# A change to a kernel

A Trainium2 kernel in raw Bass. Each change is traced through the code before it is run; then its result is given, and at the end why.

## The kernel

This version passes the check below. Parts that the changes do not touch are left out, as marked.

~~~python
from contextlib import ExitStack
import numpy as np
import concourse.bass as bass
from concourse import mybir
F32 = mybir.dt.float32
BF16 = mybir.dt.bfloat16
I32 = mybir.dt.int32
ALU = mybir.AluOpType
ACT = mybir.ActivationFunctionType
AX = mybir.AxisListType
NODES, H, EDGES, HEADS, LAT = 1250, 512, 20000, 4, 128
P = 125
NT = NODES // P
KT = H // 128
EC = EDGES // P
BUCKETS = NT * NT
CAP = 256
SLOTS = BUCKETS * CAP
CHUNKS = SLOTS // 128
BASES = 30
LN_EPS = 1e-5
NEG = -3.0e38
SLOPE = 0.2
RGCN0, RGCN1, CONV0, CONV1, SAGE0, SAGE1, SAGE2, GAT = range(8)
LAYERS = [RGCN0, RGCN1, CONV0, CONV1, SAGE0, SAGE1, SAGE2]
def is_rgcn(l):
    return l in (RGCN0, RGCN1)
def is_conv(l):
    return l in (CONV0, CONV1)
def is_sage(l):
    return l in (SAGE0, SAGE1, SAGE2)
def act_groups(l):
    return 3 if is_rgcn(l) else 1
def vec_groups(l):
    return 0 if l == GAT else 1
def build(nc, a, out):
    ctx = ExitStack()
    with ctx:
        def sb(name, shape, dt=F32):
            return ctx.enter_context(nc.sbuf_tensor(name, shape, dt))
        def sem(name):
            return ctx.enter_context(nc.semaphore(name))
        def scratch(name, shape, dt):
            return nc.dram_tensor(name, shape, dt, kind="Internal").ap()
# ... lines 45 to 54 left out
        big = sb("big", [128, 12500 + NT * H])
        adj = big[:, 0:12500].bitcast(BF16).rearrange("p (r k n) -> p r k n", r=2, k=NT)
# ... lines 57 to 65 left out
        stage_w = h_all[:, 0:5, :].rearrange("p a b -> p (a b)")[:, 0:2500].rearrange("p (n k c) -> p n k c", n=2, k=NT)
# ... lines 67 to 79 left out
        table = edges[:, 800:1600].rearrange("p (j f) -> p j f", f=4)
        iota4 = edges[:, 0:256].bitcast(BF16).rearrange("p (c j) -> p c j", j=4)
        node_bf = edges[:, 1600:1800].bitcast(BF16).rearrange("p (v j) -> p v j", v=2)
        coef_bf = edges[:, 1800:2200].bitcast(BF16).rearrange("p (v j) -> p v j", v=4)
# ... lines 84 to 112 left out
        ps = ctx.enter_context(nc.psum_tensor("ps", [128, 8, 512], F32))
# ... lines 114 to 139 left out
        basis2_used = sem("basis2_used")
        sum_moved = sem("sum_moved")
# ... lines 142 to 157 left out
        zact_mm = sem("zact_mm")
        zact_out = sem("zact_out")
        zvec_mm = sem("zvec_mm")
        zvec_out = sem("zvec_out")
        split_done = sem("split_done")
        agg_mm = sem("agg_mm")
        agg_out = sem("agg_out")
        x_stored = [sem(f"x_stored{n}") for n in range(2)]
        hin_stored = sem("hin_stored")
        hot_ready = sem("hot_ready")
        hot_used = sem("hot_used")
        pair_act = sem("pair_act")
        pair_vec = sem("pair_vec")
        stage_out = [sem(f"stage_out{n}") for n in range(2)]
        typed_stored = sem("typed_stored")
        count_in = sem("count_in")
        slab_in = [sem(f"slab_in{n}") for n in range(4)]
        deg_mm = sem("deg_mm")
        deg_out = sem("deg_out")
        gat_in = sem("gat_in")
        a_in = sem("a_in")
        score_w_ready = sem("score_w_ready")
# ... lines 180 to 198 left out
        gat_typed = sem("gat_typed")
        def pair_hot(m):
            def view(flat, floats):
                return flat[:, floats].bitcast(BF16).rearrange("p (v c j) -> p v c j", c=128, j=4)
            work_flat = work[:, :, :].rearrange("p a b -> p (a b)")
            if m % 3 < 2:
                hots = view(work_flat, slice(1536 * (m % 3), 1536 * (m % 3 + 1)))
                return [hots[:, v] for v in range(6)], hots[:, 0:2], hots[:, 2:6]
            nodes = view(h_all[:, :, :].rearrange("p a b -> p (a b)"), slice(8 * H, 9 * H))
            coefs = view(work_flat, slice(3072, 4096))
            return [nodes[:, v] for v in range(2)] + [coefs[:, v] for v in range(4)], nodes, coefs
        def slab(n):
            return big[0:P, 6250 + 1250 * (n % 4):6250 + 1250 * (n % 4) + 1250]
# ... lines 212 to 216 left out
        def hT_tile(g):
            return hT[:, g % 2] if g < NT * GAT else hT_gat[:, g - NT * GAT]
# ... lines 219 to 231 left out
        before = rk[0:P, 1860:1960]
# ... lines 233 to 242 left out
        TOP_AT, TOP_ROWS_AT = 5, 8
        def vector_neg(i):
            return i >= (HEADS - 2) * NT and i % 2 == 1
        def top_bank(h):
            return 7 if h % 2 == 0 else 3
        block = ctx.enter_context(nc.Block())
        def overflowed(eng):
            eng.wait_ge(overflow_ready, 1)
            return eng.value_load(overflow[0:1, 0:1], min_val=0, max_val=1)
        def rest_tiles_before(l):
            return NT * sum(not is_conv(m) for m in range(l))
        def rest_before(l):
            n = NT * sum(2 if is_rgcn(m) else 1 if is_sage(m) else 0 for m in range(l))
            return n + (NT if l > SAGE0 else 0)
        def rows(ap2d, t):
            return ap2d[t * P:(t + 1) * P, :]
        def z_before(l, kind):
            return NT * sum(kind(m) for m in range(l))
        def agg_before(l):
            return NT * l
        def splits_before(l):
            return NT * sum(2 if is_rgcn(m) else 1 if is_sage(m) else 0 for m in range(l))
        def loads_before(l):
            return sum(4 if is_rgcn(m) or m == GAT else 3 for m in range(l))
        def wait_tiles(eng, n):
            if n <= NT * GAT:
                eng.wait_ge(zvec_mm, n)
            else:
                eng.wait_ge(zact_mm, z_before(GAT, act_groups) + n - NT * GAT)
        FIRST_BASIS2 = 38
        BEFORE_Z = 16
        EARLY = BEFORE_Z + 3 * NT
        FIRST_STD = 46
        NBAS = 2 * BASES
        @block.sync
        def _(sp):
# ... lines 279 to 282 left out
            def load_basis2(n):
                b, kh = divmod(n, 2)
                buffers = 4 if n < EARLY else 2
                if n >= buffers:
                    sp.wait_ge(basis2_used, n - buffers + 1)
                sp.dma_start(early_ring[:, n % 4] if n < EARLY else basis2_ring[:, n % 2],
                             a["L0_gnn_basis2"][b].rearrange("(k p) f -> p k f", p=128)[:, 2 * kh:2 * kh + 2, :]
                             ).then_inc(basis2_in[n % 4], 16)
# ... lines 291 to 307 left out
            with sp.If(general == 0):
                sp.dma_start(table, table_d.rearrange("(p j) f -> p j f", p=128)).then_inc(table_in, 16)
                for qd in range(NT):
                    sp.wait_ge(pair_act, 5 * (qd + 1))
                    sp.dma_start(weight_d[qd], stage_w[0:P, qd % 2].rearrange("p k c -> p (k c)")).then_inc(stage_out[qd % 2], 16)
                    sp.dma_start(count_d[:, qd, :], stage_c[0:P, qd % 2].rearrange("p k c -> p (k c)")).then_inc(stage_out[qd % 2], 16)
                for n in range(2):
                    sp.wait_ge(stage_out[n], 16 * NT)
            with sp.Else():
                for n, name in enumerate(("src", "dst", "edge_type_2")):
                    sp.dma_start(raw_in[:, n * EC:(n + 1) * EC].bitcast(I32), a[name].rearrange("(p c) -> p c", p=P)).then_inc(raw_ready, 16)
                sp.dma_start(raw_in[:, 3 * EC:], a["edge_weight"].rearrange("(p c) -> p c", p=P)).then_inc(raw_ready, 16)
                with sp.Fori(0, NT) as qd:
                    sp.wait_ge(pair_vec, 5 * qd + 6)
                    sp.dma_start(weight_d[bass.ds(qd, 1)].rearrange("o p n -> p (o n)"), stage_w[0:P, 0].rearrange("p k c -> p (k c)")).then_inc(row_stored, 16)
                    sp.dma_start(total_d[:, bass.ds(qd, 1), :].rearrange("p o n -> p (o n)"), stage_w[0:P, 1].rearrange("p k c -> p (k c)")).then_inc(row_stored, 16)
                    sp.dma_start(count_d[:, bass.ds(qd, 1), :].rearrange("p o n -> p (o n)"), stage_c[0:P, 0].rearrange("p k c -> p (k c)")).then_inc(row_stored, 16)
                    sp.dma_start(count_rest_d[:, bass.ds(qd, 1), :].rearrange("p o n -> p (o n)"), stage_c[0:P, 1].rearrange("p k c -> p (k c)")).then_inc(row_stored, 16)
                    for r in range(2):
                        sp.dma_start(typed_rest_d[:, r, bass.ds(qd, 1), :].rearrange("p o n -> p (o n)"), rest_row[:, r, :]).then_inc(row_stored, 16)
                sp.wait_ge(row_stored, 96 * NT)
            def load_rests(l, src):
                wait_tiles(sp, NT * (l + 1))
                rels = 2 if is_rgcn(l) else 1
                for n in range(NT * rels if l != SAGE0 else 2 * NT):
                    t, r = divmod(n % NT if l == SAGE0 else n, rels)
                    if rest_before(l) + n:
                        sp.wait_ge(rest_used, rest_before(l) + n)
                    sp.dma_start(rest_slab, src(r, t)).then_inc(rest_in, 16)
            def typed_rest(r, t):
                return typed_rest_d[:, r, :, t * P:(t + 1) * P]
            def count_rest(r, t):
                return count_rest_d[:, t, :].rearrange("p (k c) -> p k c", k=NT)
            sp.wait_ge(pair_vec, NT * NT // 2)
            sp.dma_start(typed_d, adj[0:P]).then_inc(typed_stored, 16)
            with sp.If(general != 0):
                load_rests(RGCN0, typed_rest)
            for n in range(EARLY, NBAS):
                load_basis2(n)
            with sp.If(general != 0):
                load_rests(RGCN1, typed_rest)
            for l in (CONV0, CONV1):
                for t in range(NT):
                    n = (l - CONV0) * NT + t
                    if n == 0:
                        sp.wait_ge(agg_mm, agg_before(CONV0))
                        sp.wait_ge(typed_stored, 16)
                        sp.dma_start(adj[0:P, 0], count_d).then_inc(count_in, 16)
                    if n >= 4:
                        sp.wait_ge(agg_mm, agg_before(CONV0) + n - 3)
                    sp.dma_start(slab(n), weight_d[t]).then_inc(slab_in[n % 4], 16)
            sp.dma_start(type1_in, typed_d[:, 1]).then_inc(typed_in, 16)
            sp.wait_ge(agg_mm, agg_before(SAGE0))
            sp.dma_start(adj[0:P, 1], typed_d[:, 0]).then_inc(typed_in, 16)
            with sp.If(general != 0):
                for l in (SAGE0, SAGE1, SAGE2):
# ... lines 364 to 369 left out
            def load_head_rows(h):
                sp.wait_ge(top_row, h + 1)
                sp.dma_start(rows_d[1].rearrange("(v h) (t c) -> h v t c", v=2, t=NT)[h], top_rows[:, h % 2, :]).then_inc(rows_stored, 16)
                sp.wait_ge(rows_stored, 16 * (h + 2))
                if h >= 2:
                    sp.wait_ge(expd, NT * (h - 1))
                for v in range(2):
                    sp.dma_start(head_rows[:, h % 2, v, :], rows_d[1, 4 * v + h].partition_broadcast(128)).then_inc(headrow_in[h % 2], 16)
# ... lines 378 to 393 left out
        def _(pool):
# ... lines 395 to 401 left out
            pool.iota(iota_c[:, :], [[1, 128]], base=0, channel_multiplier=0,
                      allow_small_or_imprecise_dtypes=True).then_inc(const_ready, 1)
            pool.memset(table, -1.0).then_inc(pool_step, 1)
            pool.wait_ge(pool_step, 3)
            pool.affine_select(out=ident[:, :], in_=ident[:, :], compare_op=ALU.not_equal, fill=1.0,
                               base=0, pattern=[[-1, 128]], channel_multiplier=1).then_inc(const_ready, 1)
            pool.affine_select(out=tri[:, :], in_=tri[:, :], compare_op=ALU.is_gt, fill=0.0,
                               base=0, pattern=[[1, 128]], channel_multiplier=-1).then_inc(const_ready, 1)
            pool.dma_start(table_d.rearrange("(p j) f -> p j f", p=128), table).then_inc(table_clear, 16)
            def load_layer(l):
                if is_rgcn(l):
# ... lines 413 to 431 left out
            def load_x(q, src):
                if q >= 2:
                    pool.wait_ge(x_ready, q - 1)
                    pool.wait_ge(x_stored[q % 2], 16 * ((q - 2) // 2 + 1))
                pool.dma_start(xin[0:P, q % 2], src).then_inc(x_in[q % 2], 16)
# ... lines 437 to 457 left out
                    def load(t):
                        load_x(NT * blk + t, rows(a["x"] if blk == 0 else x_d[blk - 1], t))
                        if l == CONV1:
                            pool.dma_start(hin[0:P, t % 2], rows(hin_d, t)).then_inc(hin_in[t % 2], 16)
# ... lines 462 to 480 left out
        def _(pe):
            pe.wait_ge(const_ready, 6)
            def prefix_product():
                pe.wait_ge(totals_ready, 1)
                pe.matmul(ps[0:P, 4, 0:BUCKETS], lhsT=tri[0:P, 0:P], rhs=totals, start=True, stop=True)
                pe.matmul(ps[:, 4, 128:128 + BUCKETS], lhsT=ones_f[0:P, :], rhs=totals, start=True, stop=True).then_inc(prefix_ready, 1)
# ... lines 487 to 499 left out
            def transpose_tile(l, t):
                g = NT * l + t
                pe.wait_ge(h_ready, g + 1)
                if g >= 2:
                    pe.wait_ge(hT_ready, g - 1)
                for k in range(KT):
                    last = pe.transpose(ps[:, g % 2, k * P:(k + 1) * P], h_all[0:P, t, k * 128:(k + 1) * 128], ident[0:P, 0:P])
                last.then_inc(transposed, 1)
            def product(bank, l, t, w):
                g = NT * l + t
                for k in range(KT):
                    last = pe.matmul(bank, lhsT=hT_tile(g)[:, k, :], rhs=w(k), start=(k == 0), stop=(k == KT - 1))
                return last
            def act_bank(q):
                if q >= 2:
                    pe.wait_ge(zact_out, q - 1)
                return ps[0:P, 2 + q % 2, :]
            def vec_bank(q):
                if q >= 2:
                    pe.wait_ge(zvec_out, q - 1)
                return ps[0:P, 4 + q % 2, :]
# ... lines 521 to 534 left out
            def weight_products(l):
                pe.wait_ge(weights_in, 16 * loads_before(l + 1))
                if l == RGCN0:
                    pe.wait_ge(combined_out, 2)
                if l == RGCN1:
                    pe.wait_ge(w2_ready, 1)
                transpose_tile(l, 0)
                if l == GAT:
                    for t in range(NT):
                        if t + 1 < NT:
                            transpose_tile(l, t + 1)
                        pe.wait_ge(hT_ready, NT * l + t + 1)
                        node_scores(t)
                for t in range(NT):
                    if l != GAT:
                        if t + 1 < NT:
                            transpose_tile(l, t + 1)
                        pe.wait_ge(hT_ready, NT * l + t + 1)
                    qa = z_before(l, act_groups) + act_groups(l) * t
                    if is_rgcn(l):
                        product(act_bank(qa)[:, 0:2], l, t, lambda k: gate_w[:, l % 2, k, :]).then_inc(zact_mm, 1)
                        for r in range(2):
                            product(act_bank(qa + 1 + r), l, t, lambda k: wts[:, r, k, :]).then_inc(zact_mm, 1)
                    else:
                        last = product(act_bank(qa), l, t, lambda k: wts[:, 0, k, :])
                        last.then_inc(zact_mm, 1)
                    if l != GAT:
                        qv = z_before(l, vec_groups) + t
                        last = product(vec_bank(qv), l, t, lambda k: wts[:, 2, k, :])
                        last.then_inc(zvec_mm, 1)
            def aggregate(l):
                if is_rgcn(l) or is_sage(l):
                    pe.wait_ge(split_done, splits_before(l + 1))
                else:
                    pe.wait_ge(zact_out, z_before(l + 1, act_groups))
                if l == SAGE0:
                    pe.wait_ge(deg_out, 1)
                if not is_conv(l):
                    with pe.If(general != 0):
                        rels = 2 if is_rgcn(l) else 1
                        if l:
                            pe.wait_ge(agg_out, agg_before(l))
                        first = rest_before(l) + (NT if l == SAGE0 else 0)
                        for t in range(NT):
                            if rest_tiles_before(l) + t:
                                pe.wait_ge(rest_out, rest_tiles_before(l) + t)
                            for r in range(rels):
                                pe.wait_ge(rest_in, 16 * (first + t * rels + r + 1))
                                for k in range(NT):
                                    for s in range(3):
                                        last = pe.matmul(ps[0:P, 6, :], lhsT=rest_slab[:, k, :], rhs=parts[0:P, r, s, k, :],
                                                         start=(r == 0 and k == 0 and s == 0),
                                                         stop=(r == rels - 1 and k == NT - 1 and s == 2))
                                last.then_inc(rest_used, 1)
                        pe.wait_ge(rest_out, rest_tiles_before(l) + NT)
                for t in range(NT):
                    g = NT * l + t
                    if g >= 2:
                        pe.wait_ge(agg_out, g - 1)
                    bank = ps[0:P, 6 + g % 2, :]
                    if is_conv(l):
                        n = (l - CONV0) * NT + t
                        pe.wait_ge(slab_in[n % 4], 16 * (n // 4 + 1))
                        for k in range(NT):
                            last = pe.matmul(bank, lhsT=slab(n)[:, k * P:(k + 1) * P], rhs=zfull[0:P, k, :],
                                             start=(k == 0), stop=(k == NT - 1))
                    else:
                        rels = 2 if is_rgcn(l) else 1
                        for r in range(rels):
                            for k in range(NT):
                                lhsT = adj[0:P, r, k, t * P:(t + 1) * P] if is_rgcn(l) else adj[0:P, 0, t, k * P:(k + 1) * P]
                                for s in range(3):
                                    last = pe.matmul(bank, lhsT=lhsT, rhs=parts[0:P, r, s, k, :],
                                                     start=(r == 0 and k == 0 and s == 0),
                                                     stop=(r == rels - 1 and k == NT - 1 and s == 2))
                    last.then_inc(agg_mm, 1)
            weight_products(RGCN0)
            pe.wait_ge(zact_out, z_before(RGCN1, act_groups))
            pe.wait_ge(zvec_out, z_before(RGCN1, vec_groups))
            general = overflowed(pe)
            with pe.If(general == 0):
                for m in range(BUCKETS // 2):
                    pe.wait_ge(hot_ready, m + 1)
                    if m >= 4:
                        pe.wait_ge(pair_act, m - 3)
                        pe.wait_ge(pair_vec, m - 3)
                    hots = pair_hot(m)[0]
                    for b in range(2):
                        for v, (left, right) in enumerate(((1, (0,)), (5, (0,)), (0, (1,)), (0, (2, 3, 4)))):
                            for j in range(2):
                                for i, rr in enumerate(right):
                                    last = pe.matmul(ps[:, 2 * (m % 4) + b, v * P:(v + 1) * P], lhsT=hots[left][:, :, 2 * b + j],
                                                     rhs=hots[rr][:, 0:P, 2 * b + j], start=(j == 0 and i == 0),
                                                     stop=(j == 1 and i == len(right) - 1))
                    last.then_inc(hot_used, 1)
                pe.wait_ge(pair_act, BUCKETS // 2)
                pe.wait_ge(pair_vec, BUCKETS // 2)
            with pe.Else():
                with pe.Fori(0, NT) as qd:
                    with pe.Fori(0, NT // 2) as qp:
                        pe.wait_ge(pair_vec, 5 * qd + qp + 1)
                        for bb in range(2):
                            def chunk(c, first, last_one):
                                pe.wait_ge(chunk_hot, (10 * qd + 2 * qp + bb) * EC + c + 2)
                                for v, (left, right) in enumerate((((1, 0), (0,)), ((0, 5), (0,)), ((0, 0), (1,)), ((0, 0), (2, 3, 4)))):
                                    for rr in right:
                                        last = pe.matmul(ps[:, bb, v * P:(v + 1) * P], lhsT=onehots[0:P, left[0], left[1], :],
                                                         rhs=onehots[0:P, 0, rr, 0:P], start=first and v == 0,
                                                         stop=last_one, skip_group_check=True)
                                last.then_inc(chunk_used, 1)
                            chunk(0, True, False)
                            with pe.Fori(1, EC - 1) as c:
                                chunk(c, False, False)
                            chunk(EC - 1, False, True)
                pe.wait_ge(pair_vec, BUCKETS // 2 + 1)
            aggregate(RGCN0)
            for l in LAYERS[1:]:
                weight_products(l)
                if l == SAGE0:
                    pe.wait_ge(count_in, 16)
                    pe.wait_ge(agg_out, agg_before(SAGE0))
                    for t in range(NT):
                        for k in range(NT):
                            last = pe.matmul(ps[0:P, 6, t:t + 1], lhsT=adj[0:P, 0, t, k * P:(k + 1) * P], rhs=ones_bf[0:P, 0:1],
# ... lines 659 to 669 left out
            def transpose_tops(h):
                pe.wait_ge(top_ready, h + 1)
                pe.transpose(ps[0:2 * NT, top_bank(h), 256:256 + P], score2[0:P, h].rearrange("p v t -> p (v t)"),
                             ident[0:P, 0:P]).then_inc(top_transposed, 1)
# ... lines 674 to 691 left out
        def _(act):
            act.wait_ge(const_ready, 6)
            act.wait_ge(att_in, 32)
            def copy_half(kh):
                act.wait_ge(basis_used, BASES * (kh + 1))
                for r in range(2):
                    last = act.activation(wts[:, r, 2 * kh:2 * kh + 2, :], ps[:, 2 * r:2 * r + 2, :], ACT.Copy)
                last.then_inc(combined_out, 1)
            def std(q):
                act.wait_ge(var_ready, q + 1)
                act.activation(mv[0:P, 2:3], mv[0:P, 1:2], ACT.Sqrt, bias=eps[0:P, :]).then_inc(std_ready, 1)
# ... lines 703 to 716 left out
            def copy_hT(l, t):
                g = NT * l + t
                act.wait_ge(transposed, g + 1)
                if g >= 2 and l != GAT:
                    wait_tiles(act, g - 1)
                act.activation(hT_tile(g).rearrange("p k c -> p (k c)"), ps[:, g % 2, 0:KT * P], ACT.Copy).then_inc(hT_ready, 1)
            def empty_groups(l):
                s = splits_before(l)
                if l != GAT:
                    copy_hT(l, 0)
                for t in range(NT):
# ... lines 728 to 735 left out
                    for r in range(2 if is_rgcn(l) else 1):
                        act.wait_ge(zact_mm, q + 1)
                        bank = ps[0:P, 2 + q % 2, :]
                        if is_conv(l):
                            act.activation(zfull[0:P, t, :], bank, ACT.Copy).then_inc(zact_out, 1)
                        elif l == GAT:
                            act.activation(hh[0:P, t, :, 0:LAT], bank.rearrange("p (h f) -> p h f", h=HEADS), ACT.Copy).then_inc(zact_out, 1)
                        else:
                            scale = gates[0:P, t % 2, r:r + 1] if is_rgcn(l) else 1.0
                            if s >= 2:
                                act.wait_ge(split_done, s - 1)
                            act.activation(zt[0:P, s % 2], bank, ACT.Copy, scale=scale)
                            act.activation(parts[0:P, r, 0, t, :], bank, ACT.Copy, scale=scale).then_inc(zact_out, 1)
                            s += 1
                        q += 1
            empty_groups(RGCN0)
            wait_tiles(act, NT)
            act.wait_ge(basis2_used, EARLY)
            act.activation(wts[:, 0:2].rearrange("p r k f -> p (r k f)"), early_sum.rearrange("p r k f -> p (r k f)"), ACT.Copy).then_inc(sum_moved, 1)
            def empty_pair(m):
                qd, qp = divmod(m, NT // 2)
                act.wait_ge(hot_used, m + 1)
                bank = 2 * m % 8
                def blk(v):
                    return ps[0:P, bank:bank + 2, v * P:(v + 1) * P]
                act.activation(adj[0:P, 1, qd, 2 * qp * P:2 * (qp + 1) * P].rearrange("p (n c) -> p n c", n=2), blk(1), ACT.Copy)
                if qp == 0 and qd >= 2:
                    act.wait_ge(stage_out[qd % 2], 32 * (qd // 2))
                act.activation(stage_c[0:P, qd % 2, 2 * qp:2 * qp + 2, :], blk(2), ACT.Copy)
                act.activation(stage_w[0:P, qd % 2, 2 * qp:2 * qp + 2, :], blk(3), ACT.Copy).then_inc(pair_act, 1)
            general = overflowed(act)
            with act.If(general == 0):
                for m in range(BUCKETS // 2):
                    empty_pair(m)
            for l in LAYERS[1:]:
                empty_groups(l)
                if l in (RGCN1, CONV1, SAGE2):
                    blk0 = NT * (RGCN1, CONV1, SAGE2).index(l)
                    for t in range(NT):
                        std(blk0 + t)
            for t in range(NT):
                copy_hT(GAT, t)
            act.wait_ge(score_mm, NT)
            act.activation(score_rows[:, 0:8 * P].rearrange("p (n c) -> p n c", n=2), ps[0:8, 5:7, 0:4 * P], ACT.Copy)
            act.activation(score_rows[:, 8 * P:NODES], ps[0:8, 7, 0:2 * P], ACT.Copy).then_inc(score_row, 1)
            empty_groups(GAT)
            def copy_top_rows(h):
                act.wait_ge(top_transposed, h + 1)
                if h >= 2:
                    act.wait_ge(rows_stored, 16 * h)
                act.activation(top_rows[:, h % 2, :], ps[0:2 * NT, top_bank(h), 256:256 + P], ACT.Copy).then_inc(top_row, 1)
            def below_pos(i):
                h, k = divmod(i, NT)
                if k == 0:
                    act.wait_ge(headrow_in[h % 2], 32 * (h // 2 + 1))
                if i >= 3:
                    act.wait_ge(attn, i - 2)
                if not vector_neg(i):
                    act.activation(neg_t[0:P, i % 2], head_rows[0:P, h % 2, 1, :], ACT.Relu, bias=minus_slope_dst[0:P, k, h:h + 1])
                act.activation(pos_t[0:P, i % 3], head_rows[0:P, h % 2, 0, :], ACT.Relu, bias=minus_dst[0:P, k, h:h + 1]).then_inc(pos_ready, 1)
# ... lines 796 to 799 left out
            for i in range(HEADS * NT):
                act.wait_ge(below, i + 1)
                act.activation(pos_t[0:P, i % 3], pos_t[0:P, i % 3], ACT.Exp, scale=-1.0).then_inc(expd, 1)
                if i + 2 < HEADS * NT:
                    below_pos(i + 2)
# ... lines 805 to 807 left out
        def _(dve):
            steps = [0]
            def step(ins):
                steps[0] += 1
                ins.then_inc(dve_step, 1)
                dve.wait_ge(dve_step, steps[0])
# ... lines 814 to 831 left out
            step(dve.tensor_reduce(fullest[:, :], ps[:, 4, 128:128 + BUCKETS], AX.X, ALU.max))
            dve.tensor_scalar(overflow[:, :], fullest[:, :], CAP + 0.5, None, ALU.is_ge).then_inc(overflow_ready, 1)
            for b in range(BUCKETS):
                last = dve.tensor_tensor_scan(running[:, b, :], ones_bf[0:P, :], hot[:, b, :], before[:, b:b + 1], ALU.mult, ALU.add)
# ... lines 836 to 843 left out
            def norm_relu(q, xt, ht):
                step(dve.bn_stats(stats[0:P, :], xt))
                dve.bn_aggr(mv[0:P, 0:2], stats[0:P, :]).then_inc(var_ready, 1)
                dve.wait_ge(std_ready, q + 1)
                step(dve.reciprocal(mv[0:P, 3:4], mv[0:P, 2:3]))
                step(dve.tensor_scalar(ht, xt, mv[0:P, 0:1], mv[0:P, 3:4], ALU.subtract, ALU.mult))
                dve.tensor_scalar(ht, ht, 0.0, None, ALU.max).then_inc(h_ready, 1)
            def sum_basis2(n, sums):
                b, kh = divmod(n, 2)
# ... lines 853 to 879 left out
            for t in range(NT):
                dve.tensor_scalar(h_all[0:P, t], h_all[0:P, t], 0.0, None, ALU.max).then_inc(h_ready, 1)
            summed = [BEFORE_Z]
            for n in range(6, BEFORE_Z):
                sum_basis2(n, early_sum)
            def one_more(l):
                if l == RGCN0:
                    sum_basis2(summed[0], early_sum)
                    summed[0] += 1
            dve.wait_ge(node_in, 16)
            def self_terms_and_splits(l):
                s = splits_before(l)
                dve.wait_ge(weights_in, 16 * loads_before(l + 1))
                for t in range(NT):
                    q = z_before(l, act_groups) + act_groups(l) * t
                    for r in range(0 if is_conv(l) else 2 if is_rgcn(l) else 1):
                        dve.wait_ge(zact_out, q + (2 if is_rgcn(l) else 1) + r)
                        step(dve.tensor_tensor(zt[0:P, s % 2], zt[0:P, s % 2], parts[0:P, r, 0, t, :], ALU.subtract))
                        step(dve.tensor_copy(parts[0:P, r, 1, t, :], zt[0:P, s % 2]))
                        dve.tensor_tensor(parts[0:P, r, 2, t, :], zt[0:P, s % 2], parts[0:P, r, 1, t, :], ALU.subtract).then_inc(split_done, 1)
                        s += 1
                        one_more(l)
# ... lines 902 to 904 left out
                    if is_conv(l):
                        dve.scalar_tensor_tensor(selfs[0:P, t], bank, node_scale[0:P, t:t + 1], bias[0:P, l % 2, :],
                                                 ALU.mult, ALU.add).then_inc(zvec_out, 1)
                    else:
                        dve.tensor_tensor(selfs[0:P, t], bank, bias[0:P, l % 2, :], ALU.add).then_inc(zvec_out, 1)
                    one_more(l)
            def epilogue(l, t):
# ... lines 912 to 921 left out
                if l in (RGCN0, CONV0, SAGE0, SAGE1):
                    dve.tensor_scalar(h_all[0:P, t], tmp, 0.0, None, ALU.max).then_inc(h_ready, 1)
                    return
                q = NT * (RGCN1, CONV1, SAGE2).index(l) + t
# ... lines 926 to 933 left out
                norm_relu(q, x, h_all[0:P, t])
                dve.engine_nop().then_inc(x_ready, 1)
            def add_rests(l):
                if is_conv(l):
# ... lines 938 to 940 left out
                with dve.If(general != 0):
                    for t in range(NT):
                        dve.wait_ge(rest_used, first + (t + 1) * rels)
                        if is_sage(l):
                            dve.scalar_tensor_tensor(selfs[0:P, t], ps[0:P, 6, :], inv_deg[0:P, t:t + 1], selfs[0:P, t], ALU.mult, ALU.add).then_inc(rest_out, 1)
                        else:
                            dve.tensor_tensor(selfs[0:P, t], ps[0:P, 6, :], selfs[0:P, t], ALU.add).then_inc(rest_out, 1)
                    dve.wait_ge(rest_out, rest_tiles_before(l) + NT)
            self_terms_and_splits(RGCN0)
            def all_edges():
                dve.wait_ge(raw_ready, 64)
                started = [0]
                def first(ins):
                    started[0] += 1
                    ins.then_inc(raw_step, 1)
                    dve.wait_ge(raw_step, started[0])
# ... lines 957 to 962 left out
                first(dve.tensor_copy(wbf, w))
                first(dve.tensor_copy(raw_w[:, 0, :], wbf))
                first(dve.tensor_tensor(wrest, w, raw_w[:, 0, :], ALU.subtract))
                first(dve.tensor_copy(wbf, wrest))
                first(dve.tensor_copy(raw_w[:, 1, :], wbf))
                first(dve.tensor_tensor(raw_w[:, 2, :], wrest, raw_w[:, 1, :], ALU.subtract))
                per_pair = 4 + 3 * 2 + 1
                dve.engine_nop().then_inc(chunk_hot, 1)
                dve.engine_nop().then_inc(chunk_used, 1)
                dve.engine_nop().then_inc(pair_vec, 1)
                with dve.Fori(0, NT) as qd:
                    with dve.Fori(0, NT // 2) as qp:
                        done = [0]
                        def mark(ins):
                            done[0] += 1
                            ins.then_inc(raw_step, 1)
                        def wait_marks():
                            dve.wait_ge(raw_step, started[0] + (5 * qd + qp) * per_pair + done[0])
                        for bb in range(2):
                            dve.wait_ge(chunk_hot, (10 * qd + 2 * qp + bb) * EC + 1)
                            mark(dve.tensor_scalar(rel_node[:, 0, :], raw_node[:, 0, :], tile_base[:, bass.ds(2 * qp + bb, 1)], None, ALU.subtract))
                            mark(dve.tensor_scalar(rel_node[:, 1, :], raw_node[:, 1, :], tile_base[:, bass.ds(qd, 1)], None, ALU.subtract))
                            with dve.Fori(0, EC) as c:
                                wait_marks()
                                dve.wait_ge(chunk_used, (10 * qd + 2 * qp + bb) * EC + c + 1)
                                src, dst = rel_node[:, 0, bass.ds(c, 1)], rel_node[:, 1, bass.ds(c, 1)]
                                dve.tensor_scalar(onehots[0:P, 0, 0, :], iota_c[0:P, :], src, None, ALU.is_equal)
# ... lines 990 to 992 left out
                                dve.tensor_scalar(onehots[0:P, 0, 5, :], iota_c[0:P, :], dst, raw_type[:, 1, bass.ds(c, 1)], ALU.is_equal, ALU.mult)
                                dve.tensor_scalar(onehots[0:P, 1, 0, :], iota_c[0:P, :], dst, raw_type[:, 0, bass.ds(c, 1)], ALU.is_equal, ALU.mult).then_inc(chunk_hot, 1)
                        dve.wait_ge(chunk_used, (10 * qd + 2 * qp + 2) * EC + 1)
                        def blk(v):
                            return ps[0:P, 0:2, v * P:(v + 1) * P]
                        def cols(ap):
                            return ap[:, bass.ds(qp * (2 * P), 2 * P)].rearrange("p (n c) -> p n c", n=2)
                        total = cols(stage_w[0:P, 1].rearrange("p k c -> p (k c)"))
# ... lines 1001 to 1004 left out
                            else:
                                near = cols(stage_c[0:P, 0].rearrange("p k c -> p (k c)"))
                                rest = cols(stage_c[0:P, 1].rearrange("p k c -> p (k c)"))
                            mark(dve.tensor_copy(near, blk(v)))
                            wait_marks()
                            mark(dve.tensor_tensor(rest, blk(v), near, ALU.subtract))
                        mark(dve.tensor_copy(total, blk(0)))
                        wait_marks()
                        dve.tensor_tensor(total, total, blk(1), ALU.add)
                        dve.tensor_copy(cols(stage_w[0:P, 0].rearrange("p k c -> p (k c)")), blk(3)).then_inc(pair_vec, 1)
                    dve.wait_ge(row_stored, 96 * qd + 96)
            def untyped_pair(m):
                qd, qp = divmod(m, NT // 2)
                bank = 2 * m % 8
                dve.wait_ge(pair_act, m + 1)
                at = (slice(0, P), slice(None))
                cols = slice(2 * qp * P, 2 * (qp + 1) * P)
                dve.tensor_tensor(adj[0:P, 0, qd, cols].rearrange("p (n c) -> p n c", n=2), ps[0:P, bank:bank + 2, 0:P],
                                  adj[0:P, 1, qd, cols].rearrange("p (n c) -> p n c", n=2), ALU.subtract).then_inc(pair_vec, 1)
            general = overflowed(dve)
            steps_before = steps[0]
            with dve.If(general == 0):
                dve.wait_ge(table_in, 16)
                dve.tensor_copy(iota4, iota_c[:, :].unsqueeze(2).broadcast_to([128, 128, 4]))
                dve.tensor_copy(node_bf, table[:, :, 0:2].rearrange("p j v -> p v j"))
                dve.tensor_copy(coef_bf[:, 3, :], table[:, :, 2])
                wrest = ht_tmp[:, 0, 0:CHUNKS]
                step(dve.tensor_copy(coef_bf[:, 0, :], table[:, :, 3]))
                step(dve.tensor_tensor(wrest, table[:, :, 3], coef_bf[:, 0, :], ALU.subtract))
                step(dve.tensor_copy(coef_bf[:, 1, :], wrest))
                step(dve.tensor_tensor(coef_bf[:, 2, :], wrest, coef_bf[:, 1, :], ALU.subtract))
                for m in range(BUCKETS // 2):
                    if m >= 3:
                        dve.wait_ge(hot_used, m - 2)
                    of, nodes, coefs = pair_hot(m)
                    chunks = slice(4 * m, 4 * m + 4)
                    step(dve.tensor_tensor(nodes, iota4.unsqueeze(1).broadcast_to([128, 2, 128, 4]),
                                           node_bf[:, :, chunks].unsqueeze(2).broadcast_to([128, 2, 128, 4]), ALU.is_equal))
                    dve.tensor_tensor(coefs, of[1].unsqueeze(1).broadcast_to([128, 4, 128, 4]),
                                      coef_bf[:, :, chunks].unsqueeze(2).broadcast_to([128, 4, 128, 4]), ALU.mult).then_inc(hot_ready, 1)
                    if m >= 2:
                        untyped_pair(m - 2)
                untyped_pair(BUCKETS // 2 - 2)
                untyped_pair(BUCKETS // 2 - 1)
                for n in range(2):
                    dve.wait_ge(stage_out[n], 16 * NT)
            with dve.Else():
                dve.engine_nop().then_inc(dve_step, steps[0] - steps_before)
                dve.wait_ge(sum_moved, 1)
                all_edges()
            add_rests(RGCN0)
            wait_tiles(dve, NT)
            for t in range(NT):
# ... lines 1058 to 1060 left out
            dve.wait_ge(basis2_used, 2 * BASES)
            dve.engine_nop().then_inc(w2_ready, 1)
            def score_weights(n):
                v, kp = divmod(n, 2)
                if n == 0:
                    dve.wait_ge(weights_in, 16 * loads_before(GAT + 1))
                    dve.wait_ge(a_in, 32)
                prod = hin[:, :, :]
                step(dve.tensor_tensor(prod, wts[:, 0, 2 * kp:2 * kp + 2, :], a_both[:, v:v + 1, :].broadcast_to([128, 2, H]), ALU.mult))
                step(dve.tensor_reduce(score_w[:, 2 * kp:2 * kp + 2, 4 * v:4 * v + 4], prod.rearrange("p k (h f) -> p k h f", h=HEADS), AX.X, ALU.add))
                dve.engine_nop().then_inc(score_w_ready, 1)
            for l in LAYERS[1:]:
                self_terms_and_splits(l)
# ... lines 1074 to 1090 left out
                if l == SAGE1:
                    dve.wait_ge(typed_in, 32)
                    dve.tensor_tensor(adj[0:P, 1], adj[0:P, 1], type1_in, ALU.add).then_inc(gat_typed, 1)
            step(dve.tensor_scalar(adj[0:P, 0], adj[0:P, 0], 0.0, NEG, ALU.is_equal, ALU.mult))
            dve.wait_ge(score_mm, NT)
# ... lines 1096 to 1098 left out
            def head_tops(h):
                if h == 0:
                    dve.wait_ge(adrow_in, 16 * HEADS)
                for t in range(NT):
                    step(dve.tensor_tensor_reduce(max_t, adj[0:P, 0, :, t * P:(t + 1) * P], ad_rows[0:P, h, :].rearrange("p (k c) -> p k c", k=NT),
                                                  1.0, NEG, ALU.add, ALU.max, top[0:P, h, t:t + 1]))
                src = score[0:P, :, 4 + h]
                step(dve.tensor_tensor(top[0:P, h], top[0:P, h], src, ALU.add))
                step(dve.scalar_tensor_tensor(top[0:P, h], top[0:P, h], SLOPE, top[0:P, h], ALU.mult, ALU.max))
                dve.tensor_tensor(score2[0:P, h, 0], top[0:P, h], src, ALU.subtract)
                dve.scalar_tensor_tensor(score2[0:P, h, 1], src, -SLOPE, top[0:P, h], ALU.mult, ALU.add).then_inc(top_ready, 1)
            head_tops(0)
            head_tops(1)
            def finish_head(h):
                dve.wait_ge(attn_used, NT * (h + 1))
                b0 = 4 * (h % 2)
                den = ps[0:P, b0:b0 + 3, 0:3 * (LAT + 1)].rearrange("p n (c f) -> p n c f", c=3)[:, :, :, LAT]
                step(dve.tensor_scalar(rden[0:P, 0:9].rearrange("p (n c) -> p n c", n=3), den, 1e-30, None, ALU.max))
                step(dve.tensor_scalar(rden[0:P, 9:10], ps[0:P, b0 + 3, LAT:LAT + 1], 1e-30, None, ALU.max))
                step(dve.reciprocal(rden[0:P], rden[0:P]))
                for t in range(NT):
                    c0 = (t % 3) * (LAT + 1)
                    x = selfs[0:P, t, h * LAT:(h + 1) * LAT]
                    last = dve.scalar_tensor_tensor(x, ps[0:P, b0 + t // 3, c0:c0 + LAT], rden[0:P, t:t + 1], x, ALU.mult, ALU.add)
                last.then_inc(head_out, 1)
            dve.wait_ge(gat_typed, 1)
            dve.wait_ge(x3_in, 16)
            def smaller(i):
                h, k = divmod(i, NT)
                if vector_neg(i):
                    dve.tensor_scalar(neg_vec, head_rows[0:P, h % 2, 1, :], minus_slope_dst[0:P, k, h:h + 1], 0.0,
                                      ALU.add, ALU.max).then_inc(neg_ready, 1)
                    dve.wait_ge(neg_ready, sum(vector_neg(j) for j in range(i + 1)))
                dve.wait_ge(pos_ready, i + 1)
                neg = neg_vec if vector_neg(i) else neg_t[0:P, i % 2]
                dve.tensor_tensor(pos_t[0:P, i % 3], pos_t[0:P, i % 3], neg, ALU.min).then_inc(below, 1)
            def attention(count, ready):
                smaller(0)
                for i in range(HEADS * NT):
# ... lines 1138 to 1142 left out
                    ready(i)
                    dve.tensor_tensor(attn_t[0:P, i % 2], pos_t[0:P, i % 3], count(i), ALU.mult).then_inc(attn, 1)
                    if i % NT == 1 and i > NT:
                        finish_head(i // NT - 1)
# ... lines 1147 to 1155 left out
_INS = ["x", "src", "dst", "edge_type_2", "edge_weight", "node_vec",
# ... lines 1157 to 1160 left out
def kernel(**inputs):
# ... lines 1162 to 1165 left out
    for name in _INS:
        arr = np.ascontiguousarray(inputs[name])
        arrays[f"in_{name}"] = arr
        args[name] = nc.dram_tensor(f"in_{name}", arr.shape, mybir.dt.from_np(arr.dtype), kind="ExternalInput").ap()
    out = nc.dram_tensor("out_x", (NODES, H), F32, kind="ExternalOutput").ap()
# ... lines 1171 to 1174 left out
~~~

## The check

Each version is built for the chip and then run in the instruction-level simulator with its race detector on. The run must end, and the outputs must be finite and agree with the reference within bounds. A version can fail by a data race, a semaphore race, a deadlock, NaN or inf, wrong values, a read of memory that it has not written, or a refusal by the build. The simulator fills memory that was never written with NaN and refuses most reads of bytes that still belong to an earlier tile.

## Change 1, to the kernel above

~~~diff
--- before.py
+++ after.py
@@ -164,10 +164,11 @@
         agg_out = sem("agg_out")
         x_stored = [sem(f"x_stored{n}") for n in range(2)]
         hin_stored = sem("hin_stored")
+        nodes_hot = sem("nodes_hot")
         hot_ready = sem("hot_ready")
         hot_used = sem("hot_used")
         pair_act = sem("pair_act")
-        pair_vec = sem("pair_vec")
+        pair_typed = sem("pair_typed")
         stage_out = [sem(f"stage_out{n}") for n in range(2)]
         typed_stored = sem("typed_stored")
         count_in = sem("count_in")
@@ -318,7 +319,7 @@
                     sp.dma_start(raw_in[:, n * EC:(n + 1) * EC].bitcast(I32), a[name].rearrange("(p c) -> p c", p=P)).then_inc(raw_ready, 16)
                 sp.dma_start(raw_in[:, 3 * EC:], a["edge_weight"].rearrange("(p c) -> p c", p=P)).then_inc(raw_ready, 16)
                 with sp.Fori(0, NT) as qd:
-                    sp.wait_ge(pair_vec, 5 * qd + 6)
+                    sp.wait_ge(pair_typed, 5 * qd + 6)
                     sp.dma_start(weight_d[bass.ds(qd, 1)].rearrange("o p n -> p (o n)"), stage_w[0:P, 0].rearrange("p k c -> p (k c)")).then_inc(row_stored, 16)
                     sp.dma_start(total_d[:, bass.ds(qd, 1), :].rearrange("p o n -> p (o n)"), stage_w[0:P, 1].rearrange("p k c -> p (k c)")).then_inc(row_stored, 16)
                     sp.dma_start(count_d[:, bass.ds(qd, 1), :].rearrange("p o n -> p (o n)"), stage_c[0:P, 0].rearrange("p k c -> p (k c)")).then_inc(row_stored, 16)
@@ -338,7 +339,7 @@
                 return typed_rest_d[:, r, :, t * P:(t + 1) * P]
             def count_rest(r, t):
                 return count_rest_d[:, t, :].rearrange("p (k c) -> p k c", k=NT)
-            sp.wait_ge(pair_vec, NT * NT // 2)
+            sp.wait_ge(pair_typed, NT * NT // 2)
             sp.dma_start(typed_d, adj[0:P]).then_inc(typed_stored, 16)
             with sp.If(general != 0):
                 load_rests(RGCN0, typed_rest)
@@ -617,22 +618,20 @@
                     pe.wait_ge(hot_ready, m + 1)
                     if m >= 4:
                         pe.wait_ge(pair_act, m - 3)
-                        pe.wait_ge(pair_vec, m - 3)
                     hots = pair_hot(m)[0]
                     for b in range(2):
-                        for v, (left, right) in enumerate(((1, (0,)), (5, (0,)), (0, (1,)), (0, (2, 3, 4)))):
+                        for v, factors in enumerate((((1, 0), (5, 0)), ((5, 0),), ((0, 1),), ((0, 2), (0, 3), (0, 4)))):
                             for j in range(2):
-                                for i, rr in enumerate(right):
+                                for i, (left, right) in enumerate(factors):
                                     last = pe.matmul(ps[:, 2 * (m % 4) + b, v * P:(v + 1) * P], lhsT=hots[left][:, :, 2 * b + j],
-                                                     rhs=hots[rr][:, 0:P, 2 * b + j], start=(j == 0 and i == 0),
-                                                     stop=(j == 1 and i == len(right) - 1))
+                                                     rhs=hots[right][:, 0:P, 2 * b + j], start=(j == 0 and i == 0),
+                                                     stop=(j == 1 and i == len(factors) - 1))
                     last.then_inc(hot_used, 1)
                 pe.wait_ge(pair_act, BUCKETS // 2)
-                pe.wait_ge(pair_vec, BUCKETS // 2)
             with pe.Else():
                 with pe.Fori(0, NT) as qd:
                     with pe.Fori(0, NT // 2) as qp:
-                        pe.wait_ge(pair_vec, 5 * qd + qp + 1)
+                        pe.wait_ge(pair_typed, 5 * qd + qp + 1)
                         for bb in range(2):
                             def chunk(c, first, last_one):
                                 pe.wait_ge(chunk_hot, (10 * qd + 2 * qp + bb) * EC + c + 2)
@@ -646,7 +645,7 @@
                             with pe.Fori(1, EC - 1) as c:
                                 chunk(c, False, False)
                             chunk(EC - 1, False, True)
-                pe.wait_ge(pair_vec, BUCKETS // 2 + 1)
+                pe.wait_ge(pair_typed, BUCKETS // 2 + 1)
             aggregate(RGCN0)
             for l in LAYERS[1:]:
                 weight_products(l)
@@ -758,13 +757,17 @@
                 bank = 2 * m % 8
                 def blk(v):
                     return ps[0:P, bank:bank + 2, v * P:(v + 1) * P]
-                act.activation(adj[0:P, 1, qd, 2 * qp * P:2 * (qp + 1) * P].rearrange("p (n c) -> p n c", n=2), blk(1), ACT.Copy)
+                def typed(r):
+                    return adj[0:P, r, qd, 2 * qp * P:2 * (qp + 1) * P].rearrange("p (n c) -> p n c", n=2)
+                act.activation(typed(0), blk(0), ACT.Copy)
+                act.activation(typed(1), blk(1), ACT.Copy, scale=-1.0).then_inc(pair_typed, 1)
                 if qp == 0 and qd >= 2:
                     act.wait_ge(stage_out[qd % 2], 32 * (qd // 2))
                 act.activation(stage_c[0:P, qd % 2, 2 * qp:2 * qp + 2, :], blk(2), ACT.Copy)
                 act.activation(stage_w[0:P, qd % 2, 2 * qp:2 * qp + 2, :], blk(3), ACT.Copy).then_inc(pair_act, 1)
             general = overflowed(act)
             with act.If(general == 0):
+                act.wait_ge(sum_moved, 1)
                 for m in range(BUCKETS // 2):
                     empty_pair(m)
             for l in LAYERS[1:]:
@@ -969,7 +972,7 @@
                 per_pair = 4 + 3 * 2 + 1
                 dve.engine_nop().then_inc(chunk_hot, 1)
                 dve.engine_nop().then_inc(chunk_used, 1)
-                dve.engine_nop().then_inc(pair_vec, 1)
+                dve.engine_nop().then_inc(pair_typed, 1)
                 with dve.Fori(0, NT) as qd:
                     with dve.Fori(0, NT // 2) as qp:
                         done = [0]
@@ -1011,41 +1014,31 @@
                         mark(dve.tensor_copy(total, blk(0)))
                         wait_marks()
                         dve.tensor_tensor(total, total, blk(1), ALU.add)
-                        dve.tensor_copy(cols(stage_w[0:P, 0].rearrange("p k c -> p (k c)")), blk(3)).then_inc(pair_vec, 1)
+                        dve.tensor_copy(cols(stage_w[0:P, 0].rearrange("p k c -> p (k c)")), blk(3)).then_inc(pair_typed, 1)
                     dve.wait_ge(row_stored, 96 * qd + 96)
-            def untyped_pair(m):
-                qd, qp = divmod(m, NT // 2)
-                bank = 2 * m % 8
-                dve.wait_ge(pair_act, m + 1)
-                at = (slice(0, P), slice(None))
-                cols = slice(2 * qp * P, 2 * (qp + 1) * P)
-                dve.tensor_tensor(adj[0:P, 0, qd, cols].rearrange("p (n c) -> p n c", n=2), ps[0:P, bank:bank + 2, 0:P],
-                                  adj[0:P, 1, qd, cols].rearrange("p (n c) -> p n c", n=2), ALU.subtract).then_inc(pair_vec, 1)
             general = overflowed(dve)
             steps_before = steps[0]
             with dve.If(general == 0):
                 dve.wait_ge(table_in, 16)
                 dve.tensor_copy(iota4, iota_c[:, :].unsqueeze(2).broadcast_to([128, 128, 4]))
                 dve.tensor_copy(node_bf, table[:, :, 0:2].rearrange("p j v -> p v j"))
-                dve.tensor_copy(coef_bf[:, 3, :], table[:, :, 2])
+                dve.tensor_scalar(coef_bf[:, 3, :], table[:, :, 2], -1.0, None, ALU.mult)
                 wrest = ht_tmp[:, 0, 0:CHUNKS]
                 step(dve.tensor_copy(coef_bf[:, 0, :], table[:, :, 3]))
                 step(dve.tensor_tensor(wrest, table[:, :, 3], coef_bf[:, 0, :], ALU.subtract))
                 step(dve.tensor_copy(coef_bf[:, 1, :], wrest))
                 step(dve.tensor_tensor(coef_bf[:, 2, :], wrest, coef_bf[:, 1, :], ALU.subtract))
-                for m in range(BUCKETS // 2):
-                    if m >= 3:
-                        dve.wait_ge(hot_used, m - 2)
-                    of, nodes, coefs = pair_hot(m)
-                    chunks = slice(4 * m, 4 * m + 4)
-                    step(dve.tensor_tensor(nodes, iota4.unsqueeze(1).broadcast_to([128, 2, 128, 4]),
-                                           node_bf[:, :, chunks].unsqueeze(2).broadcast_to([128, 2, 128, 4]), ALU.is_equal))
-                    dve.tensor_tensor(coefs, of[1].unsqueeze(1).broadcast_to([128, 4, 128, 4]),
-                                      coef_bf[:, :, chunks].unsqueeze(2).broadcast_to([128, 4, 128, 4]), ALU.mult).then_inc(hot_ready, 1)
-                    if m >= 2:
-                        untyped_pair(m - 2)
-                untyped_pair(BUCKETS // 2 - 2)
-                untyped_pair(BUCKETS // 2 - 1)
+                for m in range(BUCKETS // 2 + 1):
+                    if m < BUCKETS // 2:
+                        if m >= 3:
+                            dve.wait_ge(hot_used, m - 2)
+                        dve.tensor_tensor(pair_hot(m)[1], iota4.unsqueeze(1).broadcast_to([128, 2, 128, 4]),
+                                          node_bf[:, :, 4 * m:4 * m + 4].unsqueeze(2).broadcast_to([128, 2, 128, 4]), ALU.is_equal).then_inc(nodes_hot, 1)
+                    if m >= 1:
+                        of, _, coefs = pair_hot(m - 1)
+                        dve.wait_ge(nodes_hot, m)
+                        dve.tensor_tensor(coefs, of[1].unsqueeze(1).broadcast_to([128, 4, 128, 4]),
+                                          coef_bf[:, :, 4 * m - 4:4 * m].unsqueeze(2).broadcast_to([128, 4, 128, 4]), ALU.mult).then_inc(hot_ready, 1)
                 for n in range(2):
                     dve.wait_ge(stage_out[n], 16 * NT)
             with dve.Else():
~~~

### Trace

1. The diff, hunk by hunk.
- Semaphores: `nodes_hot` is added; `pair_vec` becomes `pair_typed`.
- Two SP hunks rename waits; one guards the store `typed_d <- adj[0:P]`.
- PE fast branch: both `pair_vec` waits go; PSUM block v=0 gains factor (5, 0); banks `2 * (m % 4) + b` stay.
- Two PE `Else` renames.
- ACT `empty_pair`: writes `adj` r=0 from `blk(0)`, r=1 from `blk(1)` with scale -1, increments `pair_typed`; `act.wait_ge(sum_moved, 1)` precedes the loop.
- DVE `Else`: two renames.
- DVE fast branch: `untyped_pair` goes, `coef_bf[:, 3, :]` is negated, the `step` after the `nodes` write becomes `nodes_hot`, and `coefs` lags one trip.

2. Which branch runs? 20000 edges over 100 buckets average 200 against `CAP = 256`. The inputs are not printed; both branches are traced. The `Else` branches change by name only: one `engine_nop` plus 50 pairs gives 51, matching `BUCKETS // 2 + 1` and `5 * 9 + 6`.

3. Values. `hots[0]`, `hots[1]` are the node one-hots; `hots[2..4]` are `of[1]` times three weight parts; `hots[5]` is `of[1]` times `coef_bf[:, 3]`, formerly `table[:, :, 2]`, called t. Before: blk0 = h1ᵀh0, blk1 = (t·h1)ᵀh0, adj1 = blk1, adj0 = blk0 − adj1. After: `hots[5]` = −t·h1, blk0 = h1ᵀh0 − (t·h1)ᵀh0, blk1 = −(t·h1)ᵀh0, and scale -1 restores adj1. Blocks 2 and 3 do not use index 5. Padding slots hold -1.0, match no iota value, and give h1 = 0. The counts are small integers, exact in fp32 PSUM and in bf16. The values are identical.

4. PSUM flags. For v=0 the order is j0:(1,0) with start, j0:(5,0), j1:(1,0), j1:(5,0) with stop. All four precede the start of v=1. The Trainium skill, page "PSUM — Partial Sum Buffer", states that a first matmul clears the bank's written bits but not its data, so finished blocks survive later starts. `lhsT` has 128 columns each time, so every matmul covers the same four quadrants. One group is open per bank at a time.

5. Removed `pe.wait_ge(pair_vec, m - 3)`. Can PE overwrite banks still being read? The removed `untyped_pair` was the DVE reader; ACT alone now reads them. Pair 4 reuses banks 0, 1 and waits `pair_act >= 1`, attached to the `blk(3)` copy, the last of the four reads of pair 0. The same PSUM page states that the ScalarE queue is strict FIFO; the unchanged `blk(2)` read depends on that same increment. Pair 25 uses banks 2, 3 and waits 22, pair 21. Pair 49 uses banks 2, 3 and waits 46, pair 45. Each is the previous user of those banks. In the other direction `act.wait_ge(hot_used, m + 1)` now covers `blk(0)` too.

6. Readers of `adj` r=0. `aggregate(RGCN0)` follows `pe.wait_ge(pair_act, 50)`, whose last increment comes two activations behind the last `typed(1)` write in that FIFO. SP waits `pair_typed >= 50`, incremented only by ACT in this branch, on the `typed(1)` write that follows `typed(0)`; 50 means pair 49 is written. Only one engine increments it in each branch, so no wait has two ways of being met. In `Else`, SP passes `row_stored >= 960` first, so 51 is already reached. Coverage: qd 0..9, qp 0..4, columns `250 * qp` to `250 * qp + 250`, all 1250 columns.

7. Earlier users of the `adj` r=0 bytes. Does ACT write them too early? The old write was ordered after `pair_act`, `hot_used` and DVE's earlier work. The new write follows `hot_used >= m + 1`, which follows `hot_ready`, which DVE raises after `self_terms_and_splits(RGCN0)`, so DVE's history still precedes it. What was lost is the semaphore between ACT's own read of `early_sum` and the write. The definition of `early_sum` is left out; the DVE `Else` wait on `sum_moved` before `all_edges` shows it matters. `act.wait_ge(sum_moved, 1)` waits on the increment attached to that read, which ACT issued earlier, after `basis2_used >= EARLY`. It cannot block for ever, and it restores the edge.

8. Operands. Both new activations read fp32 from two PSUM banks, shape [125, 2, 125], and write bf16 SBUF at element-aligned offsets; an immediate scale on `ACT.Copy` needs no pointer. `dve.tensor_scalar(coef_bf[:, 3, :], table[:, :, 2], -1.0, None, ALU.mult)` has one SBUF input and follows `table_in >= 16`. No space is added.

9. DVE loop by hand.
- m=0: nodes(0), `nodes_hot` 1.
- m=1: nodes(1), 2; wait 1; coefs(0) with columns 0:4; `hot_ready` 1.
- m=3: wait `hot_used >= 1`; nodes(3) into slot 0; wait `nodes_hot >= 3`; coefs(2) with columns 8:12.
- m=4: wait `hot_used >= 2`; nodes(4) into slot 1; coefs(3) into slot 0, last read by PE pair 0, which needs 1.
- m=49: wait 47; nodes(49) over pair 46; coefs(48) over pair 45.
- m=50: no nodes; wait `nodes_hot >= 50`; coefs(49), columns 196:200, over pair 46, covered by the wait for 47.

`nodes_hot >= m` is met by nodes(m−1), the tensor read; one engine increments in order. `hot_ready` totals 50.

10. Does nodes(m) overwrite what coefs(m−3) reads? `hot_used >= m - 2` follows PE pair m−3, which waited `hot_ready >= m - 2`, attached to coefs(m−3). PE reads nodes(m) after `hot_ready >= m + 1`, raised by coefs(m), which waited for nodes(m).

11. Same-engine read after write. The Trainium skill, page "VectorE: DVE Perf Modes", warns that consecutive vector instructions without a semaphore can read stale data. `iota4`, `node_bf` and `coef_bf[:, 3]` are written before four `step` calls, each with its own wait, so nodes(0) and coefs(0) are separated from them. `steps[0]` drops by 50; the `Else` increment `steps[0] - steps_before` is computed and becomes 4.

12. Cycles. nodes(m) needs PE pair m−3, which needs coefs(m−3), issued in trip m−2, and ACT pair m−7. All point backwards. Trips 0 to 2 wait on no PE increment.

13. Removed DVE waits on `pair_act`. After the loop DVE waits `stage_out[n] >= 160`: five qd per parity, two DMAs of 16. The last DMAs follow `pair_act >= 50`, so DVE's later work still follows all ACT pairs and, through `hot_used`, all PE pairs. The rest of `add_rests`, `epilogue` and `sum_basis2` is left out.

14. Weighing. No printed line yields a race, a cycle or a changed value. The riskiest new access is ACT's write of `typed(0)` into `big`, closed against ACT's earlier read by `act.wait_ge(sum_moved, 1)` and against its readers by `pair_typed` and `pair_act`. The remaining risk lies in users of those bytes within unprinted lines. The version should pass.

Verdict before the run: it passes the check (chance of passing: 84 in 100).

### Result

The version passed the check.

## Why change 1 passed

A near version failed with a data race:

~~~text
RaceCondition: Single-core race (core 0)
WRITE(big) without proper synchronization with prior op READ(big) which is Activation instruction #186, but this WRITE is only synchronized with Activation instructions through #185.
Prior Instruction I-10672 : ACT Activation wait:S[basis2_used]>=46 out=[dt.float32@wts_set:[[6144, 128], [1, 4096]]] in=[dt.float32@big_set:[[17620, 128], [1, 4096]], 0, 1, 0] func=ActivationFunctionType.Copy  update:S[sum_moved]++1
Current Instruction I-10686 : ACT Activation wait:S[hot_used]>=1 out=[dt.bfloat16@big_set:[[35240, 125], [1, 250]]] in=[dt.float32@ps_set:[[4096, 125], [512, 2], [1, 125]], 0, 1, 0] func=ActivationFunctionType.Copy 
~~~

From that version to this one:

~~~diff
--- before.py
+++ after.py
@@ -768,4 +768,5 @@
             general = overflowed(act)
             with act.If(general == 0):
+                act.wait_ge(sum_moved, 1)
                 for m in range(BUCKETS // 2):
                     empty_pair(m)
~~~

The weak place is the new `act.activation(typed(0), blk(0), ACT.Copy)`. For pair 0 it writes 250 bf16 columns of `adj` r=0, the first 125 floats of rows 0 to 124 of `big`.

The message shows that `early_sum` lies in `big` and overlaps those bytes. I-10672 reads 4096 floats per partition after `basis2_used >= 46` (`EARLY` = 16 + 30) and increments `sum_moved`. I-10686 is the 250-column write and waits only for `hot_used >= 1`. That chain reaches ACT instruction #185, and the read is #186.

The message shows the rule: between two ScalarE activations, a write after a read of the same bytes needs a wait or an explicit drain that covers the read, and issue order does not count. `act.wait_ge(sum_moved, 1)`, the only line that differs, waits on the increment attached to that read, before any `empty_pair`.

The original kernel did not need it. ACT wrote only r=1, from float 6250, which a 4096-float run touching the first 125 floats cannot reach. DVE wrote r=0 after `dve.wait_ge(pair_act, m + 1)`, raised by a later ACT instruction.

The Trainium skill, page "VectorE: DVE Perf Modes", measures stale same-engine reads after writes. It does not say whether this write-after-read on ScalarE corrupts data. Neither version was run on a chip.

The trace in hindsight. Step 7 decided the case: it named ACT's read of `early_sum` against the `typed(0)` write, and the `sum_moved` wait that orders them. The overlap itself was a guess there, because the definition of `early_sum` is left out; the message confirms it. The message also settles step 2's open branch: the fast one runs, since I-10686 waits on `hot_used`. Steps 5 and 6 rested on ScalarE queue order for instructions ahead of an increment, which the simulator accepted; on a chip this is not run. For this run the pass settles the doubt of steps 13 and 14 about unprinted users of `big`.

To carry over. When a write into an aliased buffer moves to another engine, list the earlier readers and writers of those bytes, including that engine's own, and check that a wait on a semaphore attached to each such access, or for a compute access to a later compute instruction of its engine, or an explicit drain that covers it, still precedes the write.
